# A change to a kernel

A Trainium2 kernel in raw Bass. Each change is traced through the code before it is run; then its result is given, and at the end why.

## The inputs

From the reference program:

~~~python
kernel_name = 'mk_vit_tower_d2_tok_img768_r4_accd10'
~~~

The reference program's inputs, by name, type and shape:

~~~text
x: float32 [4, 3, 224, 224]
L0_tok_conv_w: float32 [192, 3, 4, 4]
L0_tok_conv_b: float32 [192]
L0_tok_k_w: float32 [96, 192]
L0_tok_k_b: float32 [96]
L0_tok_v_w: float32 [96, 192]
L0_tok_v_b: float32 [96]
L0_tok_q_w: float32 [96, 192]
L0_tok_q_b: float32 [96]
L0_tok_proj_w: float32 [192, 96]
L0_tok_proj_b: float32 [192]
L0_attn_Wq: float32 [192, 64]
L0_attn_Wk: float32 [192, 64]
L0_attn_Wv: float32 [192, 192]
L0_attn_Wf: float32 [192, 64]
L0_attn_bf: float32 [64]
L0_attn_Wo: float32 [192, 192]
L0_attn_gamma: float32 [192]
L0_attn_beta: float32 [192]
L0_ffn_w1: float32 [192, 96]
L0_ffn_b1: float32 [96]
L0_ffn_w2: float32 [96, 8]
L0_ffn_b2: float32 [8]
L0_ffn_down_w: float32 [8, 192, 256]
L0_ffn_down_b: float32 [8, 256]
L0_ffn_up_w: float32 [8, 256, 192]
L0_ffn_gamma: float32 [192]
L0_ffn_beta: float32 [192]
L1_attn_w_qkv: float32 [576, 192]
L1_attn_w_proj: float32 [192, 192]
L1_attn_b_proj: float32 [192]
L1_ffn_w_in: float32 [1024, 192]
L1_ffn_g_in: float32 [192]
L1_ffn_w_out: float32 [192, 512]
L1_ffn_g_out: float32 [512]
~~~

## The kernel

This version passes the check below. Parts that the changes do not touch are left out, as marked.

~~~python
from contextlib import ExitStack
import concourse.bass as bass
from concourse import mybir
F32 = mybir.dt.float32
F32R = mybir.dt.float32r
BF16 = mybir.dt.bfloat16
U32 = mybir.dt.uint32
I32 = mybir.dt.int32
ACT = mybir.ActivationFunctionType
ALU = mybir.AluOpType
AX = mybir.AxisListType
B = 4
TOK = 3136
D = 192
KC = 96
T = 112
TPI = TOK // T
NT = B * TPI
CH = 448
TPC = CH // T
# ... lines 21 to 23 left out
LO = 64
# ... lines 25 to 38 left out
E = 8
# ... lines 40 to 45 stand in the diff
        return ctx.enter_context(nc.sbuf_tensor(name, shape, dt))
    def ps(name, shape, dt=F32):
        return ctx.enter_context(nc.psum_tensor(name, shape, dt))
    def sem(name):
        s = ctx.enter_context(nc.semaphore(name))
        if held is not None:
            held.append(s)
        return s
# ... lines 54 to 56 left out
        sb, ps, sem = allocator(nc, ctx, held)
# ... lines 58 to 87 left out
        w_in = sem("w_in")
        x_in = sem("x_in")
# ... lines 90 to 99 left out
        y_out = sem("y_out")
# ... lines 101 to 111 left out
        dvec = sem("dvec")
        proj_rden = sem("proj_rden")
        stat_out = sem("stat_out")
# ... lines 115 to 355 left out
            def take_y(g):
                dve.wait_ge(y_mm, g + 1)
                if not (isinstance(g, int) and g == 0):
                    dve.wait_ge(y_kept, g)
                nc.vector.tensor_copy(ynext[:], pmisc[0:XS, 0:CH]).then_inc(y_out, 1)
# ... lines 361 to 436 left out
def finish_stats(nc, name, bns, mean, rstd, vtok, eps, held=(), own=None):
    with ExitStack() as ctx:
        sb, ps, sem = allocator(nc, ctx, own)
        dif = sb(f"dif_{name}", [T, NT])
        var = sb(f"var_{name}", [T, NT])
# ... lines 442 to 457 left out
        def _(dve):
# ... lines 459 to 471 left out
            def link(ins):
                count[0] = count[0] + 1
                ins.then_inc(done, 1)
                dve.wait_ge(done, count[0])
# ... lines 476 to 482 stand in the diff
    VS = D + 2
    G3 = 3
    with ExitStack() as ctx:
        sb, ps, sem = allocator(nc, ctx, held)
# ... lines 487 to 494 left out
        bet = sb("bet", [KC, 2])
# ... lines 496 to 516 left out
        bn = sb("bn2", [T, TPC, 6])
# ... lines 518 to 526 left out
        number = sb("number3", [T, E])
# ... lines 528 to 537 stand in the diff
# ... lines 538 to 540 left out
        both = sb("both3", [T, TPC, 1])
        top = sb("top3", [T, TPC, E])
        which = sb("which3", [T, TPC, E], U32)
        pick = sb("pick3", [T, TPC, 2, E])
        sel = sb("sel3", [T, TPC, E], F32R)
        run = sb("run3", [T, E])
        pos = sb("pos3", [T, TPC, E])
        spot = sb("spot3", [T, TPC, 2, E])
        row = sb("row3", [T, TPC * 2])
        idx = [sb(f"idx3_{i}", [T, TPC * 2], U32) for i in range(G3)]
        count = sb("count3", [T, E])
        more = sb("more3", [T, E, TOK * B // CH])
        need = sb("need3", [T, E])
# ... lines 554 to 569 left out
        names = ("w_in", "w_ready", "brow_mm", "minus_out", "xn_ready", "xtr_mm", "xn_half", "xH_out", "xL_out", "wx_in", "wx_high", "wx_low", "qk_mm", "ff_mm", "v_mm",
                 "v_out", "bias_out", "ntr_mm", "nT_out", "wo_mm", "h_out", "gate_in", "gate_out", "elu_in", "elu_out",
                 "cum_out", "dec_out", "qk_out", "ktr_mm", "ktok_out", "at_mm", "at_out", "st_mm", "snap_out",
                 "num_mm", "hhc", "hh_out", "agg_out", "rst_out", "h_half", "dvec", "poolc")
# ... lines 574 to 584 stand in the diff
        def _(sp):
            sp.dma_start(wx[:], ins["wx"]).then_inc(S["wx_in"], 16)
            for dst, name in ((bff, "bff"), (gam, "gam2"),
                              (bet, "bet2"), (sgn, "sgn"), (mask, "mask")):
# ... lines 589 to 595 stand in the diff
            sp.wait_ge(R["w_ready"], 2)
            for n in range(E - 1):
                r0 = E * REGION + n * CH
                sp.dma_start(rows_in[r0:r0 + CH].rearrange("(p q) d -> p (q d)", p=T), zero[:]).then_inc(
                    R["filled"], 16)
            sp.wait_ge(R["map_out"], 1)
            for e in range(E):
                r0 = sp.value_load(fill[0:1, e:e + 1], min_val=0, max_val=ROWS - CH)
# ... lines 604 to 607 left out
        def _(pool):
            for n, (buf, value) in enumerate(((ones[:], 1.0), (eps5[:], 1e-5), (mhalf[:], -0.5),
                                              (vt[:, :, D:V1], 1.0), (qt[M:128], 0.0), (kt[M:128], 0.0),
# ... lines 611 to 617 stand in the diff
                if g:
                    pool.wait_ge(S["rst_out"], g)
                pool.wait_ge(S["agg_out"], g + 1)
# ... lines 621 to 623 left out
            def factor_route(r):
                if r:
                    pool.wait_ge(R["rstd_out"], r)
                pool.wait_ge(R["agg_out"], r + 1)
                nc.gpsimd.tensor_tensor(veps3[:], agg3[:, :, 1], eps5[:], ALU.add).then_inc(R["veps_out"], 1)
# ... lines 629 to 642 stand in the diff
                                    accum_op=ALU.add).then_inc(brow_in[g % 2], 16)
# ... lines 644 to 656 stand in the diff
                    pool.wait_ge(R["high"], 2)
                    nc.gpsimd.memset(down[64:128, :, 3, :].bitcast(F32), 0.0).then_inc(R["cleared"], 1)
# ... lines 659 to 953 left out
        def _(dve):
# ... lines 955 to 1010 left out
                nc.vector.tensor_copy(tail[:], cum[:, CH - 1:CH]).then_inc(S["dvec"], 1)
# ... lines 1012 to 1015 left out
                nc.vector.scalar_tensor_tensor(elu[:], pqk[:, 0:CH], 0.0, elu[:], ALU.max, ALU.add).then_inc(S["dvec"], 1)
# ... lines 1017 to 1049 left out
            def link(ins):
                links[0] = links[0] + 1
                ins.then_inc(R["dvec"], 1)
                dve.wait_ge(R["dvec"], links[0])
# ... lines 1054 to 1067 left out
            def choose(r):
# ... lines 1069 to 1071 left out
                link(nc.vector.tensor_tensor(pick[:], number[:].unsqueeze(1).unsqueeze(1).broadcast_to([T, TPC, 2, E]),
                                             which[:, :, 0:2].unsqueeze(3).broadcast_to([T, TPC, 2, E]), ALU.is_equal))
# ... lines 1074 to 1082 stand in the diff
                                        run[:].unsqueeze(1).broadcast_to([T, TPC, E]), ALU.add).then_inc(R["pos_out"], 1)
                dve.wait_ge(R["pos_out"], r + 1)
                nc.vector.tensor_tensor(run[:], prk[:, TPC * E:(TPC + 1) * E], run[:], ALU.add).then_inc(R["rank_out"], 1)
            def places(r):
# ... lines 1087 to 1093 stand in the diff
                lo = down[rows, :, 2 + half, :]
                nc.vector.tensor_tensor(lo, lo.bitcast(F32), down[rows, :, half, :].bitcast(F32),
                                        ALU.subtract).then_inc(R["split"], 1)
            def map_tiles():
                nc.vector.tensor_copy(fill[:], run[0:1]).then_inc(R["map_out"], 1)
# ... lines 1099 to 1110 left out
                nc.vector.tensor_scalar(tile_e[:], which_e[:], float(E - 1), None, ALU.min).then_inc(R["map_out"], 1)
                link(nc.vector.tensor_tensor(gone_t[:], steps[0:1], gone_t[:], ALU.subtract))
# ... lines 1113 to 1120 stand in the diff
            nc.vector.tensor_tensor(wxl[0:64, 1], wx[0:64, 1], wxh[0:64, 1].bitcast(F32),
                                    ALU.subtract).then_inc(S["wx_low"], 1)
# ... lines 1123 to 1132 left out
            for g in range(NC + 3):
# ... lines 1134 to 1150 left out
                if here(g - 1):
# ... lines 1152 to 1157 stand in the diff
                    gate_in(g + 1)
# ... lines 1159 to 1169 left out
                    q_and_k(g + 1)
# ... lines 1171 to 1205 stand in the diff
        z = [sb(f"z3_{m}", [128, CH]) for m in range(2)]
# ... lines 1207 to 1232 stand in the diff
        def _(sp):
            sp.dma_start(downb[:], ins["downb"]).then_inc(S["w_in"], 16)
            def rows(ap, t):
                r0 = sp.value_load(tile_r[0:1, bass.ds(t, 1)], min_val=0, max_val=ROWS - CH)
                return ap[bass.ds(r0, CH)].rearrange("(p q) d -> p (q d)", p=T)
            def load(t, i):
                src = rows(rows_in, t)
# ... lines 1240 to 1245 stand in the diff
                src = down[:].bitcast(F32)[:, bass.ds(e, 1)].rearrange("p e w d -> p (e w d)")
                if after(t, 2):
# ... lines 1248 to 1254 stand in the diff
            for t in range(2):
# ... lines 1256 to 1260 left out
                             ).then_inc(up_in[half], 16)
# ... lines 1262 to 1269 stand in the diff
                return pe.value_load(tile_e[0:1, bass.ds(t, 1)], min_val=0, max_val=E - 1)
            def front(t, i, n):
                pe.wait_ge(x_in[i], 16 * (n + 1))
# ... lines 1273 to 1290 left out
            def up(t, i):
                e = expert(t)
                if isinstance(t, int) and t == 0:
# ... lines 1294 to 1300 stand in the diff
                        for n, (zz, w) in enumerate(((zh, uph), (zl, uph), (zh, upl))):
                            mm = pe.matmul(py[i][:, q // 2, (q % 2) * D:(q % 2 + 1) * D], zz[i][m][:, cols],
                                           w[:, bass.ds(2 * e + m, 1), :], start=(m + n == 0), stop=(m + n == 3),
# ... lines 1304 to 1310 stand in the diff
                if not isinstance(t, int) or t > 0:
                    up(t - 1, 1 - i)
# ... lines 1313 to 1316 left out
        def _(act):
# ... lines 1318 to 1324 left out
            def gelu(t, i):
                e = act.value_load(tile_e[0:1, bass.ds(t, 1)], min_val=0, max_val=E - 1)
                for m in range(2):
                    bias = downb[:, bass.ds(2 * e + m, 1)]
                    act.wait_ge(S["w_in"], 16)
                    if not isinstance(t, int) or t >= 1:
                        act.wait_ge(S["zl_out"], 2 * t - 1 + m)
# ... lines 1332 to 1348 stand in the diff
                               upl[:, half * E:(half + 1) * E, :].bitcast(F32)).then_inc(S["high"], 1)
            take_x(0, 0)
# ... lines 1351 to 1368 stand in the diff
                dve.wait_ge(S["xT_out"], t + 1)
# ... lines 1370 to 1414 stand in the diff
    RB = D - 128
# ... lines 1416 to 1419 left out
    with ExitStack() as ctx:
        sb, ps, sem = allocator(nc, ctx)
        gambet = sb("gambet3", [T, 2, D])
        gam = gambet[:, 0, :]
# ... lines 1424 to 1435 stand in the diff
        rst = sb("rst3", [T, TPC])
        off = sb("off3", [T, TPC])
# ... lines 1438 to 1461 left out
        spare = sb("spare4", [RB, 1])
        scale = sb("scale4", [128, 2])
# ... lines 1464 to 1473 left out
        ring = xTA[:, :, :].rearrange("p i n -> p (i n)")
# ... lines 1475 to 1484 left out
        mhalf5 = sb("mhalf5", [T, NT])
# ... lines 1486 to 1492 stand in the diff
        sx = sb("sx5", [T, TPC])
# ... lines 1494 to 1500 stand in the diff
        yr = xn2[:, :, :, :].rearrange("p i q d -> p (i q d)").rearrange("p (q n) -> p q n", q=TPC)
# ... lines 1502 to 1514 left out
# ... lines 1515 to 1521 stand in the diff
                 "wi_mm", "wi_out", "o_mm", "h_out", "dvec", "split")
        S = {n: sem(f"{n}_4") for n in names}
        names5 = ("w_in", "gin_in", "set", "wc", "wsum_mm", "wsc_out", "ready", "xq_out", "xtr_mm", "xT_out", "in_mm", "up_mm",
                  "sg_out", "y_out", "yg_out", "ssq_out", "r2_in", "r2_out", "yq_out", "ytr_mm", "yT_out", "o_mm",
                  "o_out", "stored", "dvec", "dvec2", "xg_out", "am_out", "fac_in", "fac_out", "scaled", "d2_out",
# ... lines 1527 to 1536 stand in the diff
            return 0 <= g < NC
# ... lines 1538 to 1548 left out
            def store(g):
                sp.wait_ge(F["o_out"], 2 * g + 2)
                sp.dma_start(out_t[:, g * TPC:(g + 1) * TPC, :], ho).then_inc(F["stored"], 16)
# ... lines 1552 to 1555 left out
        def _(pool):
            for n, (buf, value) in enumerate(((eps5[:], 1e-5), (mhalf[:], -0.5), (xTB[RB:RB + 1], 1.0),
                                              (wl[64:128, 1, :].bitcast(F32), 0.0))):
                nc.gpsimd.memset(buf, value).then_inc(S["w_ready"], 1)
                pool.wait_ge(S["w_ready"], n + 1)
            nc.gpsimd.memset(ones[:], 1.0).then_inc(F["set"], 1)
# ... lines 1562 to 1576 stand in the diff
                pool.wait_ge(S["veps_out"], g + 1)
# ... lines 1578 to 1580 left out
            def factor4(g):
# ... lines 1582 to 1584 left out
# ... lines 1585 to 1597 stand in the diff
                pool.wait_ge(F["fac_in"], min(n + 1, 2))
                nc.gpsimd.tensor_tensor(fac[:, cols], var[:, cols], mhalf5[:, cols], ALU.pow).then_inc(F["fac_out"], 1)
# ... lines 1600 to 1837 left out
        def _(act):
            nc.scalar.preload_act_table(ACT.Silu)
# ... lines 1840 to 1846 stand in the diff
                act.wait_ge(S["off_out"], g + 1)
# ... lines 1848 to 1854 stand in the diff
# ... lines 1855 to 1872 left out
            def magnitudes(g, c, m):
                act.wait_ge(S["qk_mm"], 3 * g + m + 1)
                if g or m:
# ... lines 1876 to 1881 stand in the diff
# ... lines 1882 to 1886 left out
# ... lines 1887 to 1894 stand in the diff
# ... lines 1895 to 1925 left out
            def take_y(g):
                for half in range(2):
                    act.wait_ge(F["ytr_mm"], 2 * g + half + 1)
                    nc.scalar.copy(yT[:, 2 * half:2 * half + 2, :],
                                   pyt[:, half, 0:2 * CH].rearrange("p (k c) -> p k c", k=2)).then_inc(F["yT_out"], 1)
# ... lines 1931 to 1952 left out
# ... lines 1953 to 1973 stand in the diff
                    ag = nc.vector.bn_aggr(agg[:, q, :], bn[:, q, :])
                ag.then_inc(S["agg_out"], 1)
# ... lines 1976 to 1979 left out
            def add_moe(g):
                hs = h[:, g * TPC:(g + 1) * TPC, :]
# ... lines 1982 to 1990 stand in the diff
                    bs = nc.vector.bn_stats(bn4[:, q, :], h[:, g * TPC + q, :])
                bs.then_inc(S["stat4_out"], 1)
# ... lines 1993 to 2024 left out
            def link(ins):
                links[0] = links[0] + 1
                ins.then_inc(S["dvec"], 1)
                dve.wait_ge(S["dvec"], links[0])
# ... lines 2029 to 2062 left out
                    nc.vector.tensor_copy(wh[:, :, dst], wT[:, :, src]).then_inc(S["split"], 1)
# ... lines 2064 to 2191 left out
            for s in range(-3, NC):
# ... lines 2193 to 2201 left out
# ... lines 2202 to 2208 stand in the diff
# ... lines 2209 to 2279 left out
def vit_tower(nc, ins, out):
    with ExitStack() as ctx:
        sb, ps, sem = allocator(nc, ctx)
        h = sb("h", [T, NT, D])
        bns = sb("bns", [T, NT, 6])
        eye = sb("eye", [128, 128])
        mean = sb("mean", [T, NT])
        rstd = sb("rstd", [T, NT])
        var = sb("var", [T, NT])
# ... lines 2289 to 2298 stand in the diff
    from concourse.bass_utils import run_bass_kernel_spmd as run
    f = {k: np.ascontiguousarray(v) for k, v in inputs.items()}
    lay = {}
# ... lines 2302 to 2335 left out
    E = 8
# ... lines 2337 to 2344 left out
    lay["downb"] = f["L0_ffn_down_b"].reshape(E * 2, 128).T
# ... lines 2346 to 2351 stand in the diff
    lay["steps"] = np.broadcast_to(np.arange(64, dtype=np.float32), (T, 64))
# ... lines 2353 to 2362 left out
    arrays, ins = {}, {}
    for name, a in lay.items():
        a = np.ascontiguousarray(a)
        arrays[f"in_{name}"] = a
        ins[name] = nc.dram_tensor(f"in_{name}", a.shape, mybir.dt.from_np(a.dtype), kind="ExternalInput").ap()
# ... lines 2368 to 2371 left out
~~~

## The check

Each version is built for the chip and then run in the instruction-level simulator with its race detector on. The run must end, and the outputs must be finite and agree with the reference within bounds. A version can fail by a data race, a semaphore race, a deadlock, NaN or inf, wrong values, a read of memory that it has not written, or a refusal by the build. The simulator fills memory that was never written with NaN and refuses most reads of bytes that still belong to an earlier tile.

## Change 1, to the kernel above

~~~diff
--- before.py
+++ after.py
@@ -40,6 +40,8 @@
 HID = 256
 REGION = TOK * B + CH
 NTILE = 2 * TOK * B // CH + E - 1
+ROW = 260
+NTOK = B * TOK
 ROWS = E * REGION + (E - 1) * CH
 def allocator(nc, ctx, held=None):
     def sb(name, shape, dt=F32):
@@ -476,7 +478,7 @@
             dve.wait_ge(ready, 1)
             dve.wait_ge(rooted, 1)
             inverse_root(nc, dve, link, rstd[:], var[:], root[:], dif[:])
-def attend_route_phase(nc, ins, h, bns, mean, rstd, minus, eye, held, gate, slot, shift, tile_e, tile_r, down,
+def attend_route_phase(nc, ins, h, bns, mean, rstd, minus, eye, held, tile_e, tile_r, down,
                        rows_in, scattered, brow_in):
     M = 64
     V1 = D + 1
@@ -528,10 +530,12 @@
         before = sb("before_in3", [T, T])
         region = sb("region3", [T, E])
         steps = sb("steps3", [T, 64])
-        zero = sb("zero3", [T, TPC * 256])
+        zero = sb("zero3", [T, TPC * ROW])
         agg3 = sb("agg3r", [T, TPC, 2])
         veps3 = sb("veps3r", [T, TPC])
-        xr = [sb(f"xr3_{i}", [T, TPC, 256]) for i in range(G3)]
+        xr = [sb(f"xr3_{i}", [T, TPC, ROW]) for i in range(G3)]
+        ticket = [sb(f"ticket3_{i}", [T, TPC, 2, 2]) for i in range(2)]
+        home = sb("home3", [T, TPC, 2])
         xrT = sb("xrT3", [KC, 2, CH])
         r1 = sb("r1", [KC + 1, CH])
         lg = sb("lg", [T, TPC, E])
@@ -574,11 +578,12 @@
         S = {n: sem(f"{n}_2") for n in names}
         route_names = ("w_in", "w_ready", "down_in", "high", "split", "cleared", "ranks_ready", "stat_out", "agg_out", "veps_out", "rstd_out", "off_out",
                        "half_out", "xr_ready", "rtr_mm", "rT_out", "r1_mm", "r1_out", "lg_mm", "mx_out", "lg_out",
-                       "ex_out", "sel_out", "rank_mm", "pos_out", "rank_out", "idx_out", "dvec", "map_out", "filled")
+                       "ex_out", "sel_out", "rank_mm", "pos_out", "rank_out", "idx_out", "dvec", "map_out", "filled",
+                       "tail_out", "tail_in")
         R = {n: sem(f"{n}_3") for n in route_names}
         down_in = [sem(f"down_in{i}_3") for i in range(2)]
         block = ctx.enter_context(nc.Block())
-        NR = 7
+        NR = 8
         def here(g):
             return 0 <= g < NC
         @block.sync
@@ -589,7 +594,7 @@
                 sp.dma_start(dst[:], ins[name]).then_inc(S["w_in"], 16)
             sp.dma_start(wo[:], ins["wo2"]).then_inc(S["w_in"], 16)
             for dst, name in ((w1[:], "w1"), (b1[:], "b1"), (w2[:], "w2"), (before[:], "before"),
-                              (number[:], "number"), (region[:], "region"), (steps[:], "steps")):
+                              (number[:], "number"), (region[:], "region"), (steps[:], "steps"), (home[:], "home")):
                 sp.dma_start(dst, ins[name]).then_inc(R["w_in"], 16)
             for half in range(2):
                 sp.dma_start(down[:, :, 2 + half, :].bitcast(F32), ins["down"][:, half]).then_inc(down_in[half], 16)
@@ -611,7 +616,8 @@
                                               (ktok[:, :, M:128], 0.0))):
                 nc.gpsimd.memset(buf, value).then_inc(S["w_ready"], 1)
                 pool.wait_ge(S["w_ready"], n + 1)
-            for n, (buf, value) in enumerate(((r1[KC:KC + 1], 1.0), (zero[:], 0.0))):
+            for n, (buf, value) in enumerate(((r1[KC:KC + 1], 1.0), (zero[:], 0.0),
+                                              *((x[:, :, 256:ROW], 0.0) for x in xr))):
                 nc.gpsimd.memset(buf, value).then_inc(R["w_ready"], 1)
                 pool.wait_ge(R["w_ready"], n + 1)
             def factor(g):
@@ -629,14 +635,19 @@
                 pool.wait_ge(R["veps_out"], r + 1)
                 nc.gpsimd.tensor_tensor(rstd[:, r * TPC:(r + 1) * TPC], veps3[:], mhalf[:], ALU.pow).then_inc(
                     R["rstd_out"], 1)
-            def scatter(r, tiles):
-                if 0 in tiles:
-                    pool.wait_ge(R["idx_out"], r + 1)
-                for q in tiles:
-                    for k in range(2):
-                        nc.gpsimd.indirect_dma_start(
-                            rows_in, bass.IndirectOffsetOnAxis(ap=idx[r % G3][:, 2 * q + k:2 * q + k + 1], axis=0),
-                            xr[r % G3][:, q, :], None).then_inc(scattered[r % G3], 16)
+            def scatter(r, k):
+                if k:
+                    pool.wait_ge(scattered[r % G3], 16 * (2 * TPC * (r // G3) + TPC))
+                else:
+                    pool.wait_ge(R["tail_out"], r + 1)
+                    pool.wait_ge(R["xr_ready"], r + 1)
+                nc.gpsimd.tensor_copy(xr[r % G3][:, :, 256:258], ticket[r % 2][:, :, k, :]).then_inc(R["tail_in"], 1)
+                pool.wait_ge(R["tail_in"], 2 * r + k + 1)
+                pool.wait_ge(R["idx_out"], r + 1)
+                for q in range(TPC):
+                    nc.gpsimd.indirect_dma_start(
+                        rows_in, bass.IndirectOffsetOnAxis(ap=idx[r % G3][:, 2 * q + k:2 * q + k + 1], axis=0),
+                        xr[r % G3][:, q, :], None).then_inc(scattered[r % G3], 16)
             def add_bias(g):
                 pool.wait_ge(S["xn_ready"], g + 1)
                 nc.gpsimd.dma_start(h[:, g * TPC:(g + 1) * TPC, :], brow[:].unsqueeze(1).broadcast_to([T, TPC, D]),
@@ -644,13 +655,13 @@
             pool.wait_ge(S["bias_out"], 1)
             for g in range(NC + 4):
                 if here(g - 4):
-                    scatter(g - 4, (0, 1))
+                    scatter(g - 4, 0)
                 if here(g - 1):
                     factor(g - 1)
                 if here(g):
                     add_bias(g)
                 if here(g - 4):
-                    scatter(g - 4, (2, 3))
+                    scatter(g - 4, 1)
                 if here(g - 1):
                     factor_route(g - 1)
                 if g == NC + 2:
@@ -1074,9 +1085,12 @@
                 nc.vector.tensor_tensor(sel[:], pick[:, :, 0, :], pick[:, :, 1, :], ALU.add).then_inc(R["sel_out"], 1)
             def share(r):
                 link(nc.vector.scalar_tensor_tensor(both[:], total[:], 1e-8, both[:], ALU.mult, ALU.add))
+                if r >= 2:
+                    dve.wait_ge(R["tail_in"], 2 * r - 2)
+                nc.vector.tensor_scalar(ticket[r % 2][:, :, :, 1], home[:], float(1 + r * CH), None, ALU.add)
                 link(nc.vector.reciprocal(both[:], both[:]))
-                link(nc.vector.tensor_tensor(gate[:, r * TPC:(r + 1) * TPC, :], top[:, :, 0:2],
-                                             both[:].broadcast_to([T, TPC, 2]), ALU.mult))
+                nc.vector.tensor_tensor(ticket[r % 2][:, :, :, 0], top[:, :, 0:2], both[:].broadcast_to([T, TPC, 2]),
+                                        ALU.mult).then_inc(R["tail_out"], 1)
             def take_rank(r):
                 dve.wait_ge(R["rank_mm"], r + 1)
                 nc.vector.tensor_tensor(pos[:], prk[:, 0:TPC * E].rearrange("p (q e) -> p q e", e=E),
@@ -1087,7 +1101,6 @@
                 link(nc.vector.tensor_tensor(spot[:], pick[:], pos[:].unsqueeze(2).broadcast_to([T, TPC, 2, E]), ALU.mult))
                 link(nc.vector.tensor_reduce(row[:], spot[:].rearrange("p q k e -> p (q k) e"), AX.X, ALU.add))
                 nc.vector.tensor_copy(idx[r % G3][:], row[:]).then_inc(R["idx_out"], 1)
-                link(nc.vector.tensor_copy(slot[:, r * 2 * TPC:(r + 1) * 2 * TPC], row[:]))
             def split_low(half):
                 rows = slice(0, 64 if half == 1 else 128)
                 dve.wait_ge(R["high"], half + 1)
@@ -1113,8 +1126,6 @@
                 link(nc.vector.tensor_scalar(which_e[:], which_e[:], float(REGION), None, ALU.mult))
                 nc.vector.scalar_tensor_tensor(tile_r[:], gone_t[:], float(CH), which_e[:], ALU.mult,
                                                ALU.add).then_inc(R["map_out"], 1)
-                nc.vector.tensor_scalar(shift[:, 1:E], need[:, 0:E - 1], float(CH), float(REGION), ALU.mult,
-                                        ALU.subtract)
             dve.wait_ge(S["wx_high"], 1)
             nc.vector.tensor_tensor(wxl[:, 0], wx[:, 0], wxh[:, 0].bitcast(F32), ALU.subtract)
             nc.vector.tensor_tensor(wxl[64:128, 1], wxh[64:128, 1].bitcast(F32), wxh[64:128, 1].bitcast(F32), ALU.subtract)
@@ -1152,6 +1163,7 @@
                     offset(g - 1)
                 if here(g - 3):
                     places(g - 3)
+                    share(g - 3)
                 if g == NC + 2:
                     map_tiles()
                 if here(g + 1):
@@ -1171,35 +1183,30 @@
                 if here(g):
                     sums_stats(g, (2, 3))
                     sums_aggr(g)
-                if here(g - 3):
-                    share(g - 3)
-def expert_phases(nc, ins, h, bns, mean, rstd, var, minus, eye, held, scattered, brow_in, out):
+def expert_phases(nc, ins, h, bns, mean, rstd, var, minus, eye, held, scattered, brow_in, returned, out):
     with ExitStack() as ctx:
         sb, ps, sem = allocator(nc, ctx)
-        rows_in = nc.dram_tensor("rows_in", [ROWS, 256], F32, kind="Internal").ap()
-        rows_out = nc.dram_tensor("rows_out", [NTILE * CH, D], F32, kind="Internal").ap()
-        gate = sb("gate3", [T, NT, 2])
-        slot = sb("slot3", [T, NT * 2])
-        place = sb("place3", [T, NT * 2], U32)
-        shift = sb("shift3", [T, E])
+        rows_in = nc.dram_tensor("rows_in", [ROWS, ROW], F32, kind="Internal").ap()
+        rows_out = nc.dram_tensor("rows_out", [1 + 2 * NTOK, D], F32, kind="Internal").ap()
         with ExitStack() as inner:
             sbi, _, _ = allocator(nc, inner)
             tile_e = sbi("tile_e", [1, 64], I32)
             tile_r = sbi("tile_r", [1, 64], I32)
             down = sbi("down", [128, E, 4, HID], F32R)
             route_sems = []
-            attend_route_phase(nc, ins, h, bns, mean, rstd, minus, eye, route_sems, gate, slot, shift, tile_e, tile_r,
+            attend_route_phase(nc, ins, h, bns, mean, rstd, minus, eye, route_sems, tile_e, tile_r,
                                down, rows_in, scattered, brow_in)
-            tile_phase(nc, ins, eye, down, slot, place, shift, tile_e, tile_r, rows_in, rows_out,
-                       held + route_sems)
-        attention_and_ffn_phase(nc, ins, h, bns, mean, rstd, var, minus, eye, gate, place, rows_out, out)
-def tile_phase(nc, ins, eye, down, slot, place, shift, tile_e, tile_r, rows_in, rows_out, held):
+            tile_phase(nc, ins, eye, down, tile_e, tile_r, rows_in, rows_out, held + route_sems, returned)
+        attention_and_ffn_phase(nc, ins, h, bns, mean, rstd, var, minus, eye, rows_out, out)
+def tile_phase(nc, ins, eye, down, tile_e, tile_r, rows_in, rows_out, held, returned):
     with ExitStack() as ctx:
         sb, ps, sem = allocator(nc, ctx)
         uph = sb("uph", [128, E * 2, D], F32R)
         upl = sb("upl", [128, E * 2, D], F32R)
         downb = sb("downb", [128, 2 * E])
-        xb = [sb(f"xb3_{i}", [T, TPC, 256]) for i in range(2)]
+        xb = [sb(f"xb3_{i}", [T, TPC, ROW]) for i in range(2)]
+        gate = [sb(f"gate3b_{i}", [T, TPC, 1]) for i in range(4)]
+        home = [sb(f"home3b_{i}", [T, TPC], U32) for i in range(4)]
         xth = [sb(f"xth3b_{i}", [128, 2, CH], F32R) for i in range(2)]
         xtl = [sb(f"xtl3b_{i}", [128, CH], F32R) for i in range(2)]
         wd = [sb(f"wd3_{i}", [128, 4, HID], F32R) for i in range(2)]
@@ -1207,26 +1214,24 @@
         zh = [[sb(f"zh{i}{m}", [128, CH], F32R) for m in range(2)] for i in range(2)]
         zl = [[sb(f"zl{i}{m}", [128, CH], F32R) for m in range(2)] for i in range(2)]
         yb = [sb(f"yb3_{i}", [T, TPC, D]) for i in range(2)]
-        moved = sb("moved3", [T, NT * 2])
-        jump = [sb(f"jump3_{i}", [T, NT * 2]) for i in range(2)]
         ptr = ps("ptr3b", [128, 2, 512])
         pz = [ps(f"pz{m}", [128, 512]) for m in range(2)]
         py = [ps(f"py3_{i}", [T, 2, 512]) for i in range(2)]
-        names = ("w_in", "xtr_mm", "xT_out", "xL_out", "down_mm", "z_out", "zl_out", "up_mm", "y_out", "dvec", "high", "split")
+        names = ("w_in", "xtr_mm", "xT_out", "xL_out", "down_mm", "z_out", "zl_out", "up_mm", "y_out", "y2_out", "high", "split",
+                 "tail_out")
         S = {n: sem(f"{n}_3b") for n in names}
         x_in = [sem(f"x_in{i}_3b") for i in range(2)]
-        y_store = [sem(f"y_store{i}_3b") for i in range(2)]
         wd_in = [sem(f"wd_in{i}_3b") for i in range(2)]
         up_in = [sem(f"up_in{i}_3b") for i in range(2)]
         block = ctx.enter_context(nc.Block())
         def tiles(eng, tile):
             for t in range(3):
-                tile(t, t % 2, t // 2)
-            with eng.Fori(0, (NTILE - 5) // 2) as k:
-                tile(3 + 2 * k, 1, 1 + k)
-                tile(4 + 2 * k, 0, 2 + k)
-            for t in (NTILE - 2, NTILE - 1):
-                tile(t, t % 2, t // 2, last=(t == NTILE - 1), enter=False)
+                tile(t, t, t // 2)
+            with eng.Fori(0, (NTILE - 5) // 4) as k:
+                for j in range(4):
+                    tile(3 + j + 4 * k, (3 + j) % 4, (3 + j) // 2 + 2 * k)
+            for t in range(NTILE - 4, NTILE):
+                tile(t, t % 4, t // 2, last=(t == NTILE - 1), enter=(t < NTILE - 2))
         def after(t, n):
             return not isinstance(t, int) or t >= n
         @block.sync
@@ -1240,6 +1245,7 @@
                 if after(t, 2):
                     sp.wait_ge(S["w_in"], 16)
                     sp.wait_ge(S["xtr_mm"], t - 1)
+                    sp.wait_ge(S["tail_out"], t - 1)
                 sp.dma_start(xb[i][:].rearrange("p q d -> p (q d)"), src).then_inc(x_in[i], 16)
             def load_down(t, i):
                 e = sp.value_load(tile_e[0:1, bass.ds(t, 1)], min_val=0, max_val=E - 1)
@@ -1248,7 +1254,8 @@
                     sp.wait_ge(S["w_in"], 16)
                     sp.wait_ge(S["down_mm"], 2 * t - 2)
                 sp.dma_start(wd[i][:].bitcast(F32).rearrange("p w d -> p (w d)"), src).then_inc(wd_in[i], 16)
-            def tile(t, i, n, last=False, enter=True):
+            def tile(t, r, n, last=False, enter=True):
+                i = r % 2
                 if enter:
                     load(t + 2, i)
                     load_down(t + 2, i)
@@ -1262,8 +1269,8 @@
             for s in held:
                 sp.sem_clear(s)
             tiles(sp, tile)
-            sp.wait_ge(y_store[0], 16 * ((NTILE + 1) // 2))
-            sp.wait_ge(y_store[1], 16 * (NTILE // 2))
+            sp.wait_ge(returned[0], 16 * TPC * ((NTILE + 1) // 2))
+            sp.wait_ge(returned[1], 16 * TPC * (NTILE // 2))
         @block.tensor
         def _(pe):
             def expert(t):
@@ -1294,7 +1301,8 @@
                     pe.wait_ge(S["split"], 2)
                 pe.wait_ge(S["zl_out"], 2 * t + 2)
                 if not isinstance(t, int) or t >= 2:
-                    pe.wait_ge(S["y_out"], 2 * t - 2)
+                    pe.wait_ge(S["y_out"], t - 1)
+                    pe.wait_ge(S["y2_out"], t - 1)
                 for q in range(TPC):
                     cols = slice(q * T, (q + 1) * T)
                     for m in range(2):
@@ -1304,7 +1312,8 @@
                                            skip_group_check=True)
                     if q % 2 == 1:
                         mm.then_inc(S["up_mm"], 1)
-            def tile(t, i, n, last=False, enter=True):
+            def tile(t, r, n, last=False, enter=True):
+                i = r % 2
                 if not last:
                     front(t + 1, 1 - i, n + i)
                 down_product(t, i, n)
@@ -1332,17 +1341,22 @@
                     act.wait_ge(S["down_mm"], 2 * t + m + 1)
                     nc.scalar.activation(z[m][:], pz[m][:, 0:CH], ACT.Gelu, bias=bias)
                     nc.scalar.activation(zh[i][m][:], pz[m][:, 0:CH], ACT.Gelu, bias=bias).then_inc(S["z_out"], 1)
-            def store(t, i):
-                act.wait_ge(S["w_in"], 16)
-                act.wait_ge(S["y_out"], 2 * t + 2)
-                act.dma_start(rows_out[bass.ds(t * CH, CH)].rearrange("(p q) d -> p (q d)", p=T),
-                              yb[i][:].rearrange("p q d -> p (q d)")).then_inc(y_store[i], 16)
-            def tile(t, i, n, last=False, enter=True):
+            def take_y(t, r, n):
+                act.wait_ge(S["tail_out"], t + 1)
+                if after(t, 2):
+                    act.wait_ge(returned[r % 2], 16 * TPC * n)
+                act.wait_ge(S["up_mm"], 2 * t + 2)
+                for q in (2, 3):
+                    ac = nc.scalar.activation(yb[r % 2][:, q, :], py[r % 2][:, 1, (q - 2) * D:(q - 1) * D], ACT.Copy,
+                                              scale=gate[r][:, q, :])
+                ac.then_inc(S["y2_out"], 1)
+            def tile(t, r, n, last=False, enter=True):
+                i = r % 2
                 if not last:
                     take_x(t + 1, 1 - i)
-                if after(t, 2):
-                    store(t - 2, i)
                 gelu(t, i)
+                if not isinstance(t, int) or t > 0:
+                    take_y(t - 1, (r - 1) % 4, n + i - 1)
             def high(half):
                 act.wait_ge(up_in[half], 16)
                 nc.scalar.copy(uph[:, half * E:(half + 1) * E, :],
@@ -1351,18 +1365,17 @@
             high(0)
             high(1)
             tiles(act, tile)
-            for t in (NTILE - 2, NTILE - 1):
-                store(t, t % 2)
+            take_y(NTILE - 1, (NTILE - 1) % 4, (NTILE - 1) // 2)
         @block.gpsimd
         def _(pool):
-            def tile(t, i, n, last=False, enter=True):
-                for m in range(2):
-                    if m or not isinstance(t, int) or t > 0:
-                        pool.wait_ge(S["zl_out"], 2 * t + m)
-                    pool.wait_ge(S["z_out"], 2 * t + m + 1)
-                    nc.gpsimd.tensor_tensor(zl[i][m][:], z[m][:], zh[i][m][:].bitcast(F32),
-                                            ALU.subtract).then_inc(S["zl_out"], 1)
-            tiles(pool, tile)
+            def give_back(t, r):
+                pool.wait_ge(S["y_out"], t + 1)
+                pool.wait_ge(S["y2_out"], t + 1)
+                for q in range(TPC):
+                    nc.gpsimd.indirect_dma_start(rows_out, bass.IndirectOffsetOnAxis(ap=home[r][:, q:q + 1], axis=0),
+                                                 yb[r % 2][:, q, :], None).then_inc(returned[r % 2], 16)
+            for t in range(NTILE):
+                give_back(t, t % 4)
         @block.vector
         def _(dve):
             def take_low(t, i):
@@ -1370,45 +1383,48 @@
                 nc.vector.tensor_tensor(xtl[i][:], ptr[:, 0, 0:CH], xth[i][:, 0, :].bitcast(F32), ALU.subtract)
                 nc.vector.tensor_tensor(xth[i][64:128, 1, :], ptr[64:128, 1, 0:CH], xth[i][64:128, 1, :].bitcast(F32),
                                         ALU.subtract).then_inc(S["xL_out"], 1)
-            def take_y(t, i, n):
-                if not isinstance(t, int) or t >= 2:
-                    dve.wait_ge(y_store[i], 16 * n)
-                for pair in range(2):
-                    dve.wait_ge(S["up_mm"], 2 * t + pair + 1)
-                    nc.vector.tensor_copy(yb[i][:, 2 * pair:2 * pair + 2, :].rearrange("p q d -> p (q d)"),
-                                          py[i][:, pair, 0:2 * D]).then_inc(S["y_out"], 1)
-            def compact():
-                step = [0]
-                def link(ins):
-                    step[0] = step[0] + 1
-                    ins.then_inc(S["dvec"], 1)
-                    dve.wait_ge(S["dvec"], step[0])
-                link(nc.vector.tensor_scalar(moved[:], slot[:], float(REGION), shift[:, 1:2], ALU.is_ge, ALU.mult))
-                for e in range(2, E):
-                    nc.vector.tensor_scalar(jump[e % 2][:], slot[:], float(e * REGION), shift[:, e:e + 1], ALU.is_ge,
-                                            ALU.mult).then_inc(S["dvec"], 1)
-                    step[0] = step[0] + 1
-                    dve.wait_ge(S["dvec"], step[0])
-                    link(nc.vector.tensor_tensor(moved[:], moved[:], jump[e % 2][:], ALU.add))
-                nc.vector.tensor_tensor(place[:], slot[:], moved[:], ALU.add)
-            def tile(t, i, n, last=False, enter=True):
+            def take_tail(t, r, n):
+                dve.wait_ge(x_in[r % 2], 16 * (n + 1))
+                if after(t, 4):
+                    dve.wait_ge(returned[r % 2], 16 * TPC * (n - 1))
+                nc.vector.tensor_copy(gate[r][:], xb[r % 2][:, :, 256:257])
+                nc.vector.tensor_copy(home[r][:], xb[r % 2][:, :, 257]).then_inc(S["tail_out"], 1)
+            def lower(t, r):
+                for m in range(2):
+                    if m or not isinstance(t, int) or t > 0:
+                        dve.wait_ge(S["zl_out"], 2 * t + m)
+                    dve.wait_ge(S["z_out"], 2 * t + m + 1)
+                    nc.vector.tensor_tensor(zl[r % 2][m][:], z[m][:], zh[r % 2][m][:].bitcast(F32),
+                                            ALU.subtract).then_inc(S["zl_out"], 1)
+            def take_y(t, r, n):
+                dve.wait_ge(S["tail_out"], t + 1)
+                if after(t, 2):
+                    dve.wait_ge(returned[r % 2], 16 * TPC * n)
+                dve.wait_ge(S["up_mm"], 2 * t + 1)
+                for q in range(2):
+                    ts = nc.vector.tensor_scalar(yb[r % 2][:, q, :], py[r % 2][:, 0, q * D:(q + 1) * D],
+                                                 gate[r][:, q, :], None, ALU.mult)
+                ts.then_inc(S["y_out"], 1)
+            def tile(t, r, n, last=False, enter=True):
+                i = r % 2
                 if not last:
+                    take_tail(t + 1, (r + 1) % 4, n + i)
                     take_low(t + 1, 1 - i)
+                lower(t, r)
                 if not isinstance(t, int) or t > 0:
-                    take_y(t - 1, 1 - i, n + i - 1)
-                if isinstance(t, int) and t == 2:
-                    compact()
+                    take_y(t - 1, (r - 1) % 4, n + i - 1)
             def split_low(half):
                 dve.wait_ge(S["high"], half + 1)
                 lo = upl[:, half * E:(half + 1) * E, :]
                 nc.vector.tensor_tensor(lo, lo.bitcast(F32), uph[:, half * E:(half + 1) * E, :].bitcast(F32),
                                         ALU.subtract).then_inc(S["split"], 1)
+            take_tail(0, 0, 0)
             take_low(0, 0)
             split_low(0)
             split_low(1)
             tiles(dve, tile)
-            take_y(NTILE - 1, (NTILE - 1) % 2, (NTILE - 1) // 2)
-def attention_and_ffn_phase(nc, ins, h, bns, mean, rstd, var, minus, eye, gate, place, rows_out, out):
+            take_y(NTILE - 1, (NTILE - 1) % 4, (NTILE - 1) // 2)
+def attention_and_ffn_phase(nc, ins, h, bns, mean, rstd, var, minus, eye, rows_out, out):
     HID = 512
     MAGIC = 12582912.0
     HEAD = 16 * TPC
@@ -1424,12 +1440,10 @@
         bet = gambet[:, 1, :]
         eps5 = sb("eps5_3", [T, TPC])
         mhalf = sb("mhalf_3", [T, TPC])
-        rows = sb("rows3", [128, 4 * TPC * D])
-        yg = [rows[0:T, i * 2 * TPC * D:(i + 1) * 2 * TPC * D].rearrange("p (q k d) -> p q k d", q=TPC, k=2)
-              for i in range(2)]
-        sums3 = sb("sums3", [T, 4, TPC, D])
-        acc = [sums3[:, i, :, :] for i in range(3)]
-        yf = sums3[:, 3, :, :]
+        rows = sb("rows5", [T, TPC * HID + TPC * D])
+        sums3 = sb("sums3", [T, 5, TPC, D])
+        acc = [sums3[:, i, :, :] for i in range(4)]
+        yf = sums3[:, 4, :, :]
         bn = sb("bn3", [T, TPC, 6])
         agg = sb("agg3", [T, TPC, 2])
         veps = sb("veps3", [T, TPC])
@@ -1486,7 +1500,7 @@
         fac = sb("fac5", [T, NT])
         dif = rstd
         xg = sb("xg5", [T, TPC, D])
-        xr = rows[0:T, 4 * TPC * HID // 4:4 * TPC * HID // 4 + TPC * D].rearrange("p (q d) -> p q d", q=TPC)
+        xr = rows[:, TPC * HID:TPC * HID + TPC * D].rearrange("p (q d) -> p q d", q=TPC)
         xq = gambet[:, :, :].rearrange("p c d -> p (c d)").bitcast(BF16).rearrange("p (q d) -> p q d", q=TPC)
         xT = sb("xT5", [KC, 2, CH], BF16)
         am = sb("am5", [T, TPC])
@@ -1494,7 +1508,7 @@
         dx = [sb(f"dx5_{i}", [T, TPC]) for i in range(2)]
         sg = [sb("sg5_0", [T, HID])[:, :], wqp[0:T, 0:HID]]
         junk5 = spent[0:T, :]
-        y = rows[0:T, 0:TPC * HID].rearrange("p (q n) -> p q n", q=TPC)
+        y = rows[:, 0:TPC * HID].rearrange("p (q n) -> p q n", q=TPC)
         flat = sums3[:, :, :, :].rearrange("p i q d -> p (i q d)")
         yg5 = flat[:, 0:TPC * HID].rearrange("p (q n) -> p q n", q=TPC)
         ho = flat[:, TPC * HID:TPC * HID + TPC * D].rearrange("p (q d) -> p q d", q=TPC)
@@ -1515,7 +1529,7 @@
         def pga(g, q):
             return pqk[q % 2 if g else 0]
         pup = pg
-        names = ("e_in", "w_in", "w_ready", "xa_out", "half_out", "acc_out", "stat_out", "agg_out", "veps_out",
+        names = ("e_in", "w_in", "w_ready", "xa_out", "stat_out", "agg_out", "veps_out",
                  "rst_out", "off_out", "nrm_out", "dvec3", "hm_out", "stat4_out", "agg4_out", "veps4_out", "rst4_out",
                  "off4_out", "xn_ready", "xtr_mm", "xH_out", "xL_out", "xT_out", "qk_mm", "b_sum", "a_sum",
                  "g_mm", "g_out", "gt_mm", "gt_out", "t2_mm", "t2_out", "kv_mm", "kv_out", "m1_mm", "m1_out",
@@ -1527,10 +1541,12 @@
                   "xr_out", "yr_out", "s2_out", "ya_out")
         F = {n: sem(f"{n}_5") for n in names5}
         out_t = out.rearrange("b (t p) d -> p (b t) d", p=T)
-        gathered = [sem(f"gathered{i}_4") for i in range(2)]
+        first_in = [sem(f"first_in{i}_4") for i in range(4)]
+        both_in = [sem(f"both_in{i}_4") for i in range(4)]
+        bet_in = [sem(f"bet_in{i}_4") for i in range(4)]
         block = ctx.enter_context(nc.Block())
         NW = 5
-        LEAD = 4
+        LEAD = 5
         AFTER = CPI + 1
         APART = CPI + 1
         def here(g):
@@ -1562,15 +1578,17 @@
             pool.wait_ge(F["set"], 1)
             nc.gpsimd.memset(mhalf5[:], -0.5).then_inc(F["set"], 1)
             pool.wait_ge(F["set"], 2)
-            def gather_rows(g, tiles):
-                if 0 in tiles and g >= 2:
-                    pool.wait_ge(S["acc_out"], g - 1)
-                for q in tiles:
-                    for k in range(2):
-                        c = g * 2 * TPC + 2 * q + k
-                        nc.gpsimd.indirect_dma_start(yg[g % 2][:, q, k, :], None, rows_out,
-                                                     bass.IndirectOffsetOnAxis(ap=place[:, c:c + 1], axis=0)
-                                                     ).then_inc(gathered[g % 2], 16)
+            def add_rows(g, k):
+                if k:
+                    pool.wait_ge(first_in[g % 4], 16 * (g // 4 + 1))
+                else:
+                    pool.wait_ge(S["xa_out"], g + 1)
+                r0 = 1 + k * NTOK + g * CH
+                nc.gpsimd.dma_start(acc[g % 4], rows_out[r0:r0 + CH].rearrange("(q p) d -> p q d", p=T),
+                                    accum_op=ALU.add).then_inc((first_in, both_in)[k][g % 4], 16)
+            def add_bet(g):
+                nc.gpsimd.dma_start(h[:, g * TPC:(g + 1) * TPC, :], bet.unsqueeze(1).broadcast_to([T, TPC, D]),
+                                    accum_op=ALU.add).then_inc(bet_in[g % 4], 16)
             def factor(g):
                 pool.wait_ge(S["agg_out"], g + 1)
                 nc.gpsimd.tensor_tensor(veps[:], agg[:, :, 1], eps5[:], ALU.add).then_inc(S["veps_out"], 1)
@@ -1585,13 +1603,15 @@
                 if g >= 1:
                     pool.wait_ge(S["xn_ready"], g)
                 nc.gpsimd.tensor_tensor(rst4[:], veps4[:], mhalf[:], ALU.pow).then_inc(S["rst4_out"], 1)
+            pool.wait_ge(S["e_in"], 32)
             for s in range(-LEAD, NC):
-                if here(s + 4):
-                    gather_rows(s + 4, (0, 1, 2))
+                if here(s + 5):
+                    add_rows(s + 5, 0)
                 if here(s + 3):
                     factor(s + 3)
-                if here(s + 4):
-                    gather_rows(s + 4, (3,))
+                if here(s + 5):
+                    add_bet(s + 5)
+                    add_rows(s + 5, 1)
                 if here(s + 2):
                     factor4(s + 2)
             def factor5(n, cols):
@@ -1840,7 +1860,7 @@
             def rows_entered(g):
                 for q in range(TPC):
                     t = g * TPC + q
-                    ac = nc.scalar.activation(acc[g % 3][:, q, :], h[:, t, :], ACT.Identity, bias=minus[:, t:t + 1],
+                    ac = nc.scalar.activation(acc[g % 4][:, q, :], h[:, t, :], ACT.Identity, bias=minus[:, t:t + 1],
                                               scale=rstd[:, t:t + 1])
                 ac.then_inc(S["xa_out"], 1)
             def rows_normed(g):
@@ -1848,7 +1868,7 @@
                 if g:
                     act.wait_ge(S["hm_out"], g)
                 for q in range(TPC):
-                    ac = nc.scalar.activation(yf[:, q, :], acc[g % 3][:, q, :], ACT.Identity, bias=off[:, q:q + 1],
+                    ac = nc.scalar.activation(yf[:, q, :], acc[g % 4][:, q, :], ACT.Identity, bias=off[:, q:q + 1],
                                               scale=rst[:, q:q + 1])
                 ac.then_inc(S["nrm_out"], 1)
             def normalise(g):
@@ -1876,6 +1896,7 @@
                     act.wait_ge(S["a_sum"], 2 * g + m // 2)
                 nc.scalar.activation(junk, pqk[0][:, 0:CH], ACT.Abs,
                                      accum_out=sums[g // CPI % 2][:, m, c:c + 1]).then_inc(S["a_sum"], 1)
+            rows_entered(0)
             for s in range(-LEAD, NC):
                 b, c = divmod(s, CPI)
                 if s >= 0:
@@ -1887,8 +1908,8 @@
                 if s >= 0:
                     copies(s)
                     magnitudes(s, c, 0)
-                if here(s + 4):
-                    rows_entered(s + 4)
+                if here(s + 6):
+                    rows_entered(s + 6)
                 if s >= 0:
                     magnitudes(s, c, 2)
                     if c == CPI - 1:
@@ -1953,21 +1974,10 @@
             take_y(NC - 1)
         @block.vector
         def _(dve):
-            def add_experts(g):
-                dve.wait_ge(S["xa_out"], g + 1)
-                dve.wait_ge(gathered[g % 2], 16 * 2 * TPC * (g // 2 + 1))
-                for k in range(2):
-                    for q in range(TPC):
-                        st = nc.vector.scalar_tensor_tensor(acc[g % 3][:, q, :], yg[g % 2][:, q, k, :],
-                                                            gate[:, g * TPC + q, k:k + 1], acc[g % 3][:, q, :],
-                                                            ALU.mult, ALU.add)
-                    if k == 0:
-                        st.then_inc(S["half_out"], 1)
-                        dve.wait_ge(S["half_out"], g + 1)
-                st.then_inc(S["acc_out"], 1)
-                dve.wait_ge(S["acc_out"], g + 1)
-                for q in range(TPC):
-                    bs = nc.vector.bn_stats(bn[:, q, :], acc[g % 3][:, q, :])
+            def sum_stats(g):
+                dve.wait_ge(both_in[g % 4], 16 * (g // 4 + 1))
+                for q in range(TPC):
+                    bs = nc.vector.bn_stats(bn[:, q, :], acc[g % 4][:, q, :])
                 bs.then_inc(S["stat_out"], 1)
                 dve.wait_ge(S["stat_out"], g + 1)
                 for q in range(TPC):
@@ -1982,9 +1992,8 @@
                 dve.wait_ge(S["nrm_out"], g + 1)
                 nc.vector.tensor_tensor(yf, yf, gam.unsqueeze(1).broadcast_to([T, TPC, D]),
                                         ALU.mult).then_inc(S["dvec3"], 1)
-                nc.vector.tensor_tensor(hs, hs, bet.unsqueeze(1).broadcast_to([T, TPC, D]),
-                                        ALU.add).then_inc(S["dvec3"], 1)
-                dve.wait_ge(S["dvec3"], 2 * g + 2)
+                dve.wait_ge(S["dvec3"], g + 1)
+                dve.wait_ge(bet_in[g % 4], 16 * (g // 4 + 1))
                 nc.vector.tensor_tensor(hs, hs, yf, ALU.add).then_inc(S["hm_out"], 1)
                 dve.wait_ge(S["hm_out"], g + 1)
                 for q in range(TPC):
@@ -2202,7 +2211,7 @@
                 if here(s + 2):
                     offset(s + 2)
                 if here(s + 3):
-                    add_experts(s + 3)
+                    sum_stats(s + 3)
                 if s >= CPI and c == 0:
                     keys_mapped(b - 1)
                 if s >= CPI and c == 1:
@@ -2289,10 +2298,11 @@
         minus = sb("minus", [T, NT])
         scattered = [sem(f"scattered{i}_3") for i in range(3)]
         brow_in = [sem(f"brow_in{i}_2") for i in range(2)]
+        returned = [sem(f"returned{i}_3b") for i in range(2)]
         mixer_sems, ln1_sems = [], []
         mixer_phase(nc, ins, h, bns, eye, mixer_sems)
         finish_stats(nc, "ln1", bns, mean, rstd, var, 1e-5, mixer_sems, ln1_sems)
-        expert_phases(nc, ins, h, bns, mean, rstd, var, minus, eye, ln1_sems, scattered, brow_in, out)
+        expert_phases(nc, ins, h, bns, mean, rstd, var, minus, eye, ln1_sems, scattered, brow_in, returned, out)
 def kernel(**inputs):
     import numpy as np
     import concourse.bacc as bacc
@@ -2346,6 +2356,8 @@
     lay["up"] = f["L0_ffn_up_w"].reshape(E, 2, 128, D).transpose(2, 0, 1, 3)
     lay["gam3"] = np.broadcast_to(f["L0_ffn_gamma"], (T, D))
     lay["bet3"] = np.broadcast_to(f["L0_ffn_beta"], (T, D))
+    lay["home"] = (np.arange(T, dtype=np.float32)[:, None, None] + T * np.arange(TPC, dtype=np.float32)[None, :, None]
+                   + np.float32(NTOK) * np.arange(2, dtype=np.float32)[None, None, :])
     lay["before"] = np.triu(np.ones((T, T), np.float32), 1)
     lay["number"] = np.broadcast_to(np.arange(E, dtype=np.float32), (T, E))
     lay["region"] = np.broadcast_to(np.arange(E, dtype=np.float32) * REGION, (T, E))
~~~

### Trace

1. Hunks in order.
- Constants: `ROW = 260` and `NTOK`. `gate`, `slot` and `shift` leave the signatures.
- Attend/route phase: `zero`, `xr` and `rows_in` widen to 260 columns. New `ticket` (2 slots) and `home`; new semaphores `tail_out` and `tail_in`; `NR` goes from 7 to 8. `scatter` is split by k instead of by tile halves, and `share` moves earlier.
- `expert_phases`: `rows_out` becomes `[1 + 2 * NTOK, D]`, and `gate`, `slot`, `place` and `shift` go.
- Tile phase: `gate`/`home` with 4 slots. GpSimd now scatters results, VectorE takes over `zl`, and evacuation of `py` is split between VectorE and ScalarE. The loop is unrolled by 4.
- Last phase: gathers are replaced by accumulating DMAs into `acc` (4 slots). `bet` is added to `h` by DMA, `LEAD = 5`, and `rows`/`sums3` are resized.
- Host: `home` input and global `returned`.

2. Counters in the route setup. `home` is the eighth DMA on `R["w_in"]`, and `NR = 8` matches. `w_ready` grows to 5; `zero` is still the second memset, with a wait after each, so `sp.wait_ge(R["w_ready"], 2)` still covers it. The three memsets fill columns 256 to 259 of each `xr`, so columns 258 and 259 are written before any scatter reads them.

3. Ticket slots. `share(r)` writes `ticket[r % 2]` after `tail_in >= 2r - 2`. Scatters 0 to r-2 make 2(r-1) copies, so slot r-2 has been drained. At r=2 the wait is 2; at r=27 it is 52. `tail_out` rides on the second of two VectorE writes, and the Trainium skill's strict-FIFO statement for that engine covers the first. GpSimd waits `r + 1`, which is right.

4. Can that new wait deadlock? VectorE at g=r+3 needs `scatter(r-2, 1)`, which GpSimd runs at g=r+2 behind `add_bias(r+2)`. That waits `xn_ready`, which belongs to group r+2, and VectorE has passed group r+2's statistics one trip earlier. Then GpSimd waits its own k=0 DMAs: `16 * (2 * TPC * (r // G3) + TPC)`. For r=0 that is 64, and for r=3 it is 192. Every DMA issued so far on that semaphore is in the count, so no later increment can meet it. No cycle appears.

5. Is the `xr` tail safe while k=0 is in flight? The k=1 `tensor_copy` follows that count, and `tail_in >= 2r + k + 1` precedes the DMAs. For k=0, release by `scatter(r-3)` goes through `xr_ready`, whose writer is left out.

6. `share(g-3)` directly after `places(g-3)`: `pick` for that group already exists, so `choose(g-3)` has run. Where `both` and `total` are filled is left out; nothing printed between the old and the new place writes them.

7. Home addresses. The value is p + 112q + 12544k + 1 + 448r. The reader takes `r0 = 1 + k * NTOK + g * CH` with `(q p) d -> p q d`, the same numbering. The largest is 25088, inside 25089 rows, and it is exact in fp32. Padding rows are zero-filled across all 260 columns, so they carry gate 0 and home 0, and land in row 0. Row 0 is never read.

8. Does row 0 make a race? Padding in one tile puts repeated index 0 in a DMA, and neighbouring DMAs from `give_back` may all write row 0 with no wait between them. The Trainium skill says that a repeated index keeps one writer's data and that DMAs on one queue are not ordered. The bytes are dead, so values cannot suffer; still, by definition these are unordered writes to one DRAM row. Whether a detector resolves indirect rows on one queue so finely is not shown. This stays open as the chief risk.

9. Tile numbering. NTILE is 63. The head does 0,1,2; the loop runs 14 trips of 4, t=3 to 58; the tail does 59 to 62. For j=0 to 3 in the first trip: (t,r,n) = (3,3,1), (4,0,2), (5,1,2), (6,2,3). All equal t%4 and t//2. `enter` stops after t=60, whose load is tile 62.

10. `take_tail(t+1, (r+1)%4, n+i)`: from t=3 it handles tile 4 with n=2 and waits `returned[0] >= 64`, i.e. tile 0 returned, which frees `gate[0]`/`home[0]`. Both readers of `gate` precede `give_back` through `y_out` and `y2_out`. SP reloads `xb` after `tail_out >= t-1`, which covers tile t-2.

11. `take_y(t-1, ..., n+i-1)`: for tile 2, n=1 waits `returned[0] >= 64`, so `yb[0]` is free. `give_back(2)` comes only after that wait, so its increments cannot stand in for tile 0's. The final SP waits are 2048 and 1984 for 32 and 31 tiles, matching.

12. PSUM. VectorE reads `py[..][:, 0]` and ScalarE `py[..][:, 1]`, separate banks. PE refills after `y_out >= t-1` and `y2_out >= t-1`, which covers tile t-2. VectorE waits `up_mm` 2t+1 and ScalarE 2t+2. ScalarE's `scale=gate[r][:, q, :]` is a `[T,1]` pointer, legal by the Trainium skill's ScalarE page.

13. Order of engines in tile t: PE does front(t+1), down(t), up(t-1); ScalarE take_x(t+1), gelu(t), take_y(t-1); VectorE tail, low, `lower(t)`, take_y(t-1). up(t-1) needs `lower(t-1)` from the previous trip and evacuation of t-3. No cycle. `zl[i]` reuse is behind `z_out(t)`, behind `down_mm(t)`, which PE issues after up(t-2); matmuls complete in program order.

14. Last phase. `rows_entered(0)` before the loop plus s+6 covers 0 to 27. `add_rows(s+5, 0)` waits `xa_out` s+6, produced one ScalarE trip earlier. k=1 waits `first_in`, so the two accumulates on one `acc` do not overlap, as the skill requires. `add_bet(g)` follows that `xa_out` wait, so ScalarE has read `h`.

15. `acc[g % 4]` reuse: `rows_entered(s+6)` overwrites group s+2. `factor4(s+2)` runs in the same trip and needs `add_moe(s+2)`, which needs `nrm_out` s+3, so `rows_normed(s+2)` belongs to trip s at the latest. Its exact line, before `rows_entered`, is left out.

16. Semaphore reuse: `bet_in[g%4]` is raised again at trip g-1, after `factor4(g)` at trip g-2, which depends on VectorE having waited for group g. `both_in` is likewise behind `factor(g)`. `dvec3` is now one per group, and `g + 1` matches.

17. Aliases and space: `rows` holds 2048+768 columns, exactly `y` and `xr`. `flat` has 3840 columns and its uses end at 2816. Last-phase bytes change by +3072, -1024 and -2720, a net shrink; the tile phase shrinks too.

18. Weighing: every count printed closes. The riskiest new access is the scatter into `rows_out`; its live rows are closed by the unique `home` numbers and the final `returned` waits, and only dead row 0 is written without order. A pass is forecast, with a data race as the main alternative.

Verdict before the run: it passes the check (chance of passing: 66 in 100).

### Result

The version failed with a data race.

~~~text
RaceCondition: Single-core race (core 0)
WRITE(rows_out) without proper synchronization with prior op WRITE(rows_out) that updates returned0_3b to 16, but this WRITE only waited on returned0_3b >= 0. Both are SDMA packets (numbered per (queue, engine) ring, over the whole run, in the order their producers registered them): prior is packets on SWDGE queue 0 (qPoolDynamic) engines 14,15 (#252 on engine 0); current is packets on SWDGE queue 0 (qPoolDynamic) engines 14,15 (#253 on engine 0): the two DMAs spray these bytes over their engines differently (or the simulator does not know which engine moves which byte of one of them, as for a [cut]
Prior Instruction I-15583 :  PL DMACopy out=[dt.float32@rows_out_set:[[192, 25089], [1, 192]]] in=[dt.float32@yb3_0_set:[[768, 112], [1, 192]], dt.uint32@home3b_0_set:[[4, 112], [1, 1]], R[Pool_last_index_15581]] queue=qPoolDynamic mode=Copy oob_is_err=True cce_op=AluOpType.bypass single_packet=False ant_dge_precooked=False  update:S[returned0_3b]+=16
Current Instruction I-15586 :  PL DMACopy out=[dt.float32@rows_out_set:[[192, 25089], [1, 192]]] in=[dt.float32@yb3_0_set+192:[[768, 112], [1, 192]], dt.uint32@home3b_0_set+1:[[4, 112], [1, 1]], R[Pool_last_index_15584]] queue=qPoolDynamic mode=Copy oob_is_err=True cce_op=AluOpType.bypass single_packet=False ant_dge_precooked=False  update:S[returned0_3b]+=16
~~~

## Trying a fix

Step 8 named this fault. I-15583 and I-15586 are `give_back(0)` at q=0 and q=1: the prior raises `returned0_3b` to 16, the current waited for 0. Padding sends both to row 0. A completion wait before each next scatter, within and across tiles, must order them.

~~~diff
--- before.py
+++ after.py
@@ -1373,4 +1373,8 @@
                 pool.wait_ge(S["y2_out"], t + 1)
                 for q in range(TPC):
+                    if q:
+                        pool.wait_ge(returned[r % 2], 16 * (TPC * (t // 2) + q))
+                    elif t:
+                        pool.wait_ge(returned[(t - 1) % 2], 16 * TPC * ((t + 1) // 2))
                     nc.gpsimd.indirect_dma_start(rows_out, bass.IndirectOffsetOnAxis(ap=home[r][:, q:q + 1], axis=0),
                                                  yb[r % 2][:, q, :], None).then_inc(returned[r % 2], 16)
~~~

Every scatter now follows the full completion of the one before: tile 0 waits 16, 32, 48, and tile 1 starts after 64. GpSimd waits only for DMAs it has already issued, so no cycle arises. Repeated index 0 inside one DMA remains, on a row nobody reads. No space is added. The main risk is a second fault in the last phase, whose left-out order the first run never reached. Chance of passing: 70 in 100.

The patched version failed with a data race.

~~~text
RaceCondition: Single-core race (core 0)
WRITE(sums3) without proper synchronization with prior op READ(sums3) which is Activation instruction #1585, but this WRITE is only synchronized with Activation instructions through #1580.
Prior Instruction I-21315 : ACT Activation wait:S[off_out_4]>=1 out=[dt.float32@sums3_set+3072:[[3840, 112], [1, 192]]] in=[dt.float32@sums3_set:[[3840, 112], [1, 192]], dt.float32@off3_set:[[4, 112], [1, 1]], dt.float32@rst3_set:[[4, 112], [1, 1]], 0] func=ActivationFunctionType.Identity 
Current Instruction I-21319 : ACT Activation out=[dt.float32@sums3_set:[[3840, 112], [1, 192]]] in=[dt.float32@h_set+3072:[[21504, 112], [1, 192]], dt.float32@minus_set+16:[[112, 112], [1, 1]], dt.float32@rstd_set+16:[[112, 112], [1, 1]], 0] func=ActivationFunctionType.Identity 
~~~

### A second try, on top of the first

The first fault is gone: the run now reaches the last phase, where a fault that it hid shows. Prior I-21315 is `rows_normed(0)` at q=0, reading `acc[0]` at `sums3_set`. Current I-21319 reads `h_set+3072`, that is tile 16, so it is `rows_entered(4)` overwriting `acc[0]`. Both run on ScalarE at s=-2, four instructions apart. The read is Activation instruction #1585, but the write is synchronized only through #1580. The change's `rows_entered(s + 6)` with `acc[g % 4]` overwrites group s+2, normalised in that same trip; the old s+4 with `g % 3` overwrote s+1. Step 15 relied on issue order. A completion wait must stand before the overwrite: `nrm_out` at g-3, group g-4's count. Inside `rows_entered` it covers every reuse.

~~~diff
--- before.py
+++ after.py
@@ -1863,4 +1863,6 @@
             nc.scalar.preload_act_table(ACT.Silu)
             def rows_entered(g):
+                if g >= 4:
+                    act.wait_ge(S["nrm_out"], g - 3)
                 for q in range(TPC):
                     t = g * TPC + q
~~~

For g=4 the wait is 1, raised by the last activation of `rows_normed(0)`; for g=27 it is 24, from group 23 in trip 21. The first reuse follows its `rows_normed` directly, so the count is already issued and no cycle appears. The remaining risk lies in later trips that no run has reached: `add_bet` beside readers of `h`, the alias of `sums3` and `rows`, and the bounds on values. Chance of passing: 77 in 100.

The patched version passed the check.

The run confirms both patches together; the patched version was not run on a chip. The `nrm_out` wait cures the overwrite of `acc`. The kept waits in `give_back` cure the first race with more order than needed: they give up overlap between all scatters, padded or not. Repeated index 0 inside one DMA stays. Where the first forecast says that GpSimd "waits only for DMAs it has already issued", only the new waits do; `y_out` and `y2_out` are still awaited.

## Why change 1 failed

The first message gives the deciding rule: two unordered writes to the same DRAM bytes fail. That they fail even when dead follows from the code, where nothing reads row 0. Before the change `store` wrote `rows_out[bass.ds(t * CH, CH)]`, disjoint rows for each tile.

The second message gives another rule: between two ScalarE activations like these, an overwrite needs a wait or an explicit drain that covers the completion of the earlier read; issue order is not enough. Before the change, `rows_normed(s + 2)` waited `hm_out` at s+2. That count follows the VectorE wait for group s+1's `nrm_out`, the very group whose slot was overwritten. With four slots the overwritten group is s+2, which that wait does not reach. The line that calls `rows_normed` is left out; that it runs just before `rows_entered` in the trip is read from the message, where I-21315 and I-21319 are four apart.

A chip would not be harmed by row 0: `add_rows` starts at `1 + k * NTOK + g * CH`, so nothing reads it. Not run on a chip.

The trace in hindsight. Step 8 reached the first cause: "neighbouring DMAs from `give_back` may all write row 0 with no wait between them". It then let the verdict rest on whether the detector "resolves indirect rows on one queue so finely", and on dead bytes. Neither excuses the race: the check lists a data race as a failure of its own, beside wrong values. Step 18 repeats the error by weighing "only dead row 0" as a mere alternative.

Step 15 missed the second fault. It asked whether `rows_normed(s+2)` is issued before `rows_entered(s+6)`, and stopped there instead of looking for a wait that shows the read complete. So step 18's "every count printed closes" was not enough: the missing wait has no count to recount. The patched version adds it.

The recounted numbers in steps 7, 9, 11 and 17 hold: largest home 25088, loop to t=58, final waits 2048 and 1984, and 2816 columns of 3840.

To carry over. When a change turns direct stores into indirect scatters, find where padding rows point: if several DMAs in flight share a dump row, this checker reports a race although no one reads the row. When it changes how far ahead a slot is refilled, find the wait that shows the last read complete, even on the same engine.
